# Attention output division: reciprocal of the row sums moved to the vector engine in quarters, with the GpSimd division shortened to three steps

A Trainium2 kernel in raw Bass, reviewed for correctness before it was run.

## The reference

~~~python
import numpy as np
import jax
import jax.numpy as jnp
def _softmax(x, axis=-1):
    return jax.nn.softmax(x, axis=axis)
def _gelu(x):
    return jax.nn.gelu(x, approximate=True)
def _silu(x):
    return jax.nn.silu(x)
def _sigmoid(x):
    return jax.nn.sigmoid(x)
def _layernorm(x, axis=-1, eps=1e-05):
    m = jnp.mean(x, axis=axis, keepdims=True)
    v = jnp.var(x, axis=axis, keepdims=True)
    return (x - m) / jnp.sqrt(v + eps)
def _scatter_add(tgt, idx, src, axis=0):
    return tgt.at[idx].add(src)
def _segment_sum(src, seg, n):
    return jax.ops.segment_sum(src, seg, n)
kernel_name = 'mk_flamingo_gated_d2_seqx_r4_c39691'
def setup_inputs(seed: int=0):
    np.random.seed(seed)
    _w = jnp.asarray
    def _rec_inputs():
        import jax
        import jax.numpy as jnp
        _rk = jax.random.key(seed)
        x = -0.000125 + 0.9999 * jax.random.normal(jax.random.fold_in(_rk, 1), (2, 512, 1024), jnp.float32)
        _lenS = 512 - jax.random.randint(jax.random.fold_in(_rk, 7), (2,), 0, max(1, 512 // 4) + 1, jnp.int32)
        _lenS2 = 1024 - jax.random.randint(jax.random.fold_in(_rk, 8), (2,), 0, max(1, 1024 // 4) + 1, jnp.int32)
        _ctx_4096P = jax.random.normal(jax.random.fold_in(_rk, 11), (2, 16, 1024), jnp.float32)
        _ctx_4096c = jax.random.dirichlet(jax.random.fold_in(_rk, 511), 0.3 * jnp.ones((16,), jnp.float32), (2, 1024))
        _ctx_4096t = jnp.einsum('bsk,bkd->bsd', _ctx_4096c, _ctx_4096P)
        _ctx_4096t = _ctx_4096t * jax.lax.rsqrt(jnp.mean(jnp.square(_ctx_4096t)) + 1e-12) * 0.953939
        ctx_4096 = -5.72187e-05 + 0.999849 * (_ctx_4096t + 0.3 * jax.random.normal(jax.random.fold_in(_rk, 611), (2, 1024, 1024), jnp.float32))
        _g = jax.random.normal(jax.random.fold_in(_rk, 9001), (2, 2), jnp.float32)
        _g = jnp.sign(_g) * jnp.maximum(jnp.abs(_g), 1.0) + (_g == 0) * 1.0
        g_xattn = _g[0]
        g_ffn = _g[1]
        return (x, ctx_4096, g_xattn, g_ffn)
    x, ctx_4096, g_xattn, g_ffn = _rec_inputs()
    def _L0_xattn_setup():
        import jax, jax.numpy as jnp
        import numpy as np
        QMIN = 0.0
        QMAX = 255.0
        def fake_quant(x, scale, zp):
            s = scale.reshape(())
            z = zp.reshape(())
            q = jnp.clip(jnp.round(x / s + z), QMIN, QMAX)
            return (q - z) * s
        key = jax.random.key(seed)
        k1, k2 = jax.random.split(key)
        B, M, K, N = (4, 512, 1024, 1024)
        x1 = jax.random.normal(k1, (B, M, K), dtype=jnp.float32)
        x2 = jax.random.normal(k2, (B, K, N), dtype=jnp.float32)
        x1_scale = jnp.full((1,), 8.0 / 255.0, dtype=jnp.float32)
        x1_zp = jnp.full((1,), 128.0, dtype=jnp.float32)
        x2_scale = jnp.full((1,), 8.0 / 255.0, dtype=jnp.float32)
        x2_zp = jnp.full((1,), 128.0, dtype=jnp.float32)
        return {'x1': x1, 'x2': x2, 'x1_scale': x1_scale, 'x1_zp': x1_zp, 'x2_scale': x2_scale, 'x2_zp': x2_zp}
    _L0_xattn_all = _L0_xattn_setup()
    _L0_xattn_in = {k: v for k, v in _L0_xattn_all.items() if k in ('x1_scale', 'x1_zp', 'x2_scale', 'x2_zp')}
    del _L0_xattn_all
    def _L0_ffn_setup():
        import jax, jax.numpy as jnp
        import numpy as np
        import math
        B, S, IN, OUT = (4, 512, 1024, 1024)
        E, R, K = (8, 64, 128)
        SCALE = 64.0 / 64.0
        MULTIPLIER = 1.0
        key = jax.random.key(seed)
        ks = jax.random.split(key, 6)
        return {'x': jax.random.normal(ks[0], (B, S, IN), jnp.float32), 'W_org': jax.random.normal(ks[1], (OUT, IN), jnp.float32) * 0.02, 'lora_down': jax.random.normal(ks[2], (E, IN, R), jnp.float32) * 0.02, 'lora_up': jax.random.normal(ks[3], (E, R, OUT), jnp.float32) * 0.02, 'lora_keys': jax.random.normal(ks[4], (E, K), jnp.float32), 'Wq': jax.random.normal(ks[5], (K, IN), jnp.float32) * 0.02}
    _L0_ffn_all = _L0_ffn_setup()
    _L0_ffn_in = {k: v for k, v in _L0_ffn_all.items() if k in ('W_org', 'lora_down', 'lora_up', 'lora_keys', 'Wq')}
    del _L0_ffn_all
    def _L1_xattn_setup():
        import jax, jax.numpy as jnp
        import numpy as np
        DIM = 1024
        NUM_HEADS = 32
        NUM_KV_HEADS = 8
        HEAD_DIM = DIM // NUM_HEADS
        KV_DIM = DIM // (NUM_HEADS // NUM_KV_HEADS)
        B, S = (1, 512)
        key = jax.random.key(seed)
        ks = jax.random.split(key, 7)
        w_scale = DIM ** (-0.5)
        return {'query': jax.random.normal(ks[0], (B, S, DIM), jnp.float32), 'key': jax.random.normal(ks[1], (B, S, DIM), jnp.float32), 'value': jax.random.normal(ks[2], (B, S, DIM), jnp.float32), 'Wq': jax.random.normal(ks[3], (DIM, DIM), jnp.float32) * w_scale, 'Wk': jax.random.normal(ks[4], (DIM, KV_DIM), jnp.float32) * w_scale, 'Wv': jax.random.normal(ks[5], (DIM, KV_DIM), jnp.float32) * w_scale, 'Wo': jax.random.normal(ks[6], (DIM, DIM), jnp.float32) * w_scale}
    _L1_xattn_all = _L1_xattn_setup()
    _L1_xattn_in = {k: v for k, v in _L1_xattn_all.items() if k in ('Wq', 'Wk', 'Wv', 'Wo')}
    del _L1_xattn_all
    def _L1_ffn_setup():
        import jax, jax.numpy as jnp
        import numpy as np
        B, S, D = (4, 512, 1024)
        NUM_EXPERTS, TOP_K = (3, 2)
        def _expert_outputs(h, w1, b1, w2, b2):
            pre = jnp.einsum('bsd,edf->ebsf', h, w1) + b1[:, None, None, :]
            act = jnp.stack([jnp.tanh(pre[0]), jax.nn.gelu(pre[1], approximate=False), jax.nn.silu(pre[2])])
            return jnp.einsum('ebsf,efd->ebsd', act, w2) + b2[:, None, None, :]
        key = jax.random.key(seed)
        ks = jax.random.split(key, 8)
        scale_in = 1.0 / np.sqrt(D)
        scale_gate = 1.0 / np.sqrt(D + 1)
        return {'h': jax.random.normal(ks[0], (B, S, D), dtype=jnp.float32), 'gate_w': jax.random.uniform(ks[1], (D + 1, NUM_EXPERTS), minval=-scale_gate, maxval=scale_gate, dtype=jnp.float32), 'gate_b': jnp.zeros((NUM_EXPERTS,), dtype=jnp.float32), 'w1': jax.random.uniform(ks[2], (NUM_EXPERTS, D, D), minval=-scale_in, maxval=scale_in, dtype=jnp.float32), 'b1': jnp.zeros((NUM_EXPERTS, D), dtype=jnp.float32), 'w2': jax.random.uniform(ks[3], (NUM_EXPERTS, D, D), minval=-scale_in, maxval=scale_in, dtype=jnp.float32), 'b2': jnp.zeros((NUM_EXPERTS, D), dtype=jnp.float32)}
    _L1_ffn_all = _L1_ffn_setup()
    _L1_ffn_in = {k: v for k, v in _L1_ffn_all.items() if k in ('gate_w', 'gate_b', 'w1', 'b1', 'w2', 'b2')}
    del _L1_ffn_all
    return {'x': x, 'ctx_4096': ctx_4096, 'g_xattn': g_xattn, 'g_ffn': g_ffn, 'L0_xattn_x1_scale': _L0_xattn_in['x1_scale'], 'L0_xattn_x1_zp': _L0_xattn_in['x1_zp'], 'L0_xattn_x2_scale': _L0_xattn_in['x2_scale'], 'L0_xattn_x2_zp': _L0_xattn_in['x2_zp'], 'L0_ffn_W_org': _L0_ffn_in['W_org'], 'L0_ffn_lora_down': _L0_ffn_in['lora_down'], 'L0_ffn_lora_up': _L0_ffn_in['lora_up'], 'L0_ffn_lora_keys': _L0_ffn_in['lora_keys'], 'L0_ffn_Wq': _L0_ffn_in['Wq'], 'L1_xattn_Wq': _L1_xattn_in['Wq'], 'L1_xattn_Wk': _L1_xattn_in['Wk'], 'L1_xattn_Wv': _L1_xattn_in['Wv'], 'L1_xattn_Wo': _L1_xattn_in['Wo'], 'L1_ffn_gate_w': _L1_ffn_in['gate_w'], 'L1_ffn_gate_b': _L1_ffn_in['gate_b'], 'L1_ffn_w1': _L1_ffn_in['w1'], 'L1_ffn_b1': _L1_ffn_in['b1'], 'L1_ffn_w2': _L1_ffn_in['w2'], 'L1_ffn_b2': _L1_ffn_in['b2']}
def reference(x, ctx_4096, g_xattn, g_ffn, L0_xattn_x1_scale, L0_xattn_x1_zp, L0_xattn_x2_scale, L0_xattn_x2_zp, L0_ffn_W_org, L0_ffn_lora_down, L0_ffn_lora_up, L0_ffn_lora_keys, L0_ffn_Wq, L1_xattn_Wq, L1_xattn_Wk, L1_xattn_Wv, L1_xattn_Wo, L1_ffn_gate_w, L1_ffn_gate_b, L1_ffn_w1, L1_ffn_b1, L1_ffn_w2, L1_ffn_b2):
    import jax
    import jax.numpy as jnp
    def _L0_xattn_ref(x1, x2, x1_scale, x1_zp, x2_scale, x2_zp):
        import jax, jax.numpy as jnp
        import numpy as np
        QMIN = 0.0
        QMAX = 255.0
        def fake_quant(x, scale, zp):
            s = scale.reshape(())
            z = zp.reshape(())
            q = jnp.clip(jnp.round(x / s + z), QMIN, QMAX)
            return (q - z) * s
        q1 = fake_quant(x1, x1_scale, x1_zp)
        q2 = fake_quant(x2, x2_scale, x2_zp)
        return jnp.matmul(q1, q2)
    def _L0_ffn_ref(x, W_org, lora_down, lora_up, lora_keys, Wq):
        import jax, jax.numpy as jnp
        import numpy as np
        import math
        B, S, IN, OUT = (4, 512, 1024, 1024)
        E, R, K = (8, 64, 128)
        SCALE = 64.0 / 64.0
        MULTIPLIER = 1.0
        base = jnp.einsum('bsi,oi->bso', x, W_org)
        q = jnp.einsum('bi,ki->bk', x.mean(axis=1), Wq)
        scores = jnp.einsum('bk,ek->be', q, lora_keys) / math.sqrt(K)
        coeffs = jax.nn.softmax(scores, axis=-1)
        h = jnp.einsum('bsi,eir->bser', x, lora_down)
        delta = jnp.einsum('be,bser,ero->bso', coeffs, h, lora_up)
        return base + delta * (SCALE * MULTIPLIER)
    def _L1_xattn_ref(query, key, value, Wq, Wk, Wv, Wo):
        import jax, jax.numpy as jnp
        import numpy as np
        DIM = 1024
        NUM_HEADS = 32
        NUM_KV_HEADS = 8
        HEAD_DIM = DIM // NUM_HEADS
        KV_DIM = DIM // (NUM_HEADS // NUM_KV_HEADS)
        B, S = (1, 512)
        b, sq, _ = query.shape
        _, sk, _ = key.shape
        rep = NUM_HEADS // NUM_KV_HEADS
        q = (query @ Wq).reshape(b, sq, NUM_HEADS, HEAD_DIM).transpose(0, 2, 1, 3)
        k = (key @ Wk).reshape(b, sk, NUM_KV_HEADS, HEAD_DIM).transpose(0, 2, 1, 3)
        v = (value @ Wv).reshape(b, sk, NUM_KV_HEADS, HEAD_DIM).transpose(0, 2, 1, 3)
        k = jnp.repeat(k, rep, axis=1)
        v = jnp.repeat(v, rep, axis=1)
        scale = HEAD_DIM ** (-0.5)
        scores = jnp.einsum('bhqd,bhkd->bhqk', q, k) * scale
        probs = jax.nn.softmax(scores, axis=-1)
        out = jnp.einsum('bhqk,bhkd->bhqd', probs, v)
        out = out.transpose(0, 2, 1, 3).reshape(b, sq, DIM)
        return out @ Wo
    def _L1_ffn_ref(h, gate_w, gate_b, w1, b1, w2, b2):
        import jax, jax.numpy as jnp
        import numpy as np
        B, S, D = (4, 512, 1024)
        NUM_EXPERTS, TOP_K = (3, 2)
        def _expert_outputs(h, w1, b1, w2, b2):
            pre = jnp.einsum('bsd,edf->ebsf', h, w1) + b1[:, None, None, :]
            act = jnp.stack([jnp.tanh(pre[0]), jax.nn.gelu(pre[1], approximate=False), jax.nn.silu(pre[2])])
            return jnp.einsum('ebsf,efd->ebsd', act, w2) + b2[:, None, None, :]
        b, s, d = h.shape
        vision_len = int(s * 0.3)
        text_strength = jnp.mean(jnp.abs(h[:, vision_len:, :]), axis=(1, 2), keepdims=True)
        vision_strength = jnp.mean(jnp.abs(h[:, :vision_len, :]), axis=(1, 2), keepdims=True)
        modality_ratio = text_strength / (vision_strength + 1e-08)
        modality_ratio = jnp.broadcast_to(modality_ratio, (b, s, 1))
        router_input = jnp.concatenate([h, modality_ratio], axis=-1)
        gate_logits = router_input @ gate_w + gate_b
        gate_scores = jax.nn.softmax(gate_logits, axis=-1)
        top_val, top_idx = jax.lax.top_k(gate_scores, TOP_K)
        top_val = top_val / (jnp.sum(top_val, axis=-1, keepdims=True) + 1e-08)
        expert_out = _expert_outputs(h, w1, b1, w2, b2)
        moe_out = jnp.zeros_like(h)
        batch_idx = jnp.arange(b)
        for i in range(TOP_K):
            j = top_idx[:, 0, i]
            out_i = expert_out[j, batch_idx]
            moe_out = moe_out + top_val[..., i:i + 1] * out_i
        return moe_out
    x = x + jnp.tanh(g_xattn[0]) * _L0_xattn_ref(_layernorm(x, axis=-1), ctx_4096, L0_xattn_x1_scale, L0_xattn_x1_zp, L0_xattn_x2_scale, L0_xattn_x2_zp)
    x = x + jnp.tanh(g_ffn[0]) * _L0_ffn_ref(_layernorm(x, axis=-1), L0_ffn_W_org, L0_ffn_lora_down, L0_ffn_lora_up, L0_ffn_lora_keys, L0_ffn_Wq)
    x = x + jnp.tanh(g_xattn[1]) * _L1_xattn_ref(_layernorm(x, axis=-1), ctx_4096, ctx_4096, L1_xattn_Wq, L1_xattn_Wk, L1_xattn_Wv, L1_xattn_Wo)
    x = x + jnp.tanh(g_ffn[1]) * _L1_ffn_ref(_layernorm(x, axis=-1), L1_ffn_gate_w, L1_ffn_gate_b, L1_ffn_w1, L1_ffn_b1, L1_ffn_w2, L1_ffn_b2)
    return x
_drawn_inputs = setup_inputs
def setup_inputs(seed=0):
    import zlib
    import numpy as np
    out = dict(_drawn_inputs(seed))
    spreads = {'g_ffn': (-1.0, 0.6),
     'L1_ffn_gate_b': (0.0, 0.8),
     'L1_ffn_b1': (0.0, 0.8),
     'L1_ffn_b2': (0.0, 2.0)}
    factors = {'L0_ffn_lora_down': 8.0,
     'L0_ffn_lora_up': 8.0,
     'L0_ffn_lora_keys': 8.0,
     'L0_ffn_Wq': 8.0,
     'L1_xattn_Wq': 6.585,
     'L1_xattn_Wk': 6.633,
     'L1_ffn_gate_w': 8.0,
     'L1_ffn_w1': 8.0,
     'L1_ffn_w2': 8.0}
    for name, (base, spread) in spreads.items():
        noise = np.random.default_rng([zlib.crc32(name.encode()), seed]).standard_normal(out[name].shape)
        drawn = base * np.exp(spread * noise) if base else spread * noise
        out[name] = jnp.asarray(drawn.astype(out[name].dtype))
    for name, factor in factors.items():
        out[name] = (out[name] * factor).astype(out[name].dtype)
    return out
~~~

## The kernel before

This version passed the check below.

Parts that the change does not touch are left out, as marked.

~~~python
from contextlib import ExitStack
import numpy as np
import concourse.bass as bass
from concourse import mybir
F32 = mybir.dt.float32
BF16 = mybir.dt.bfloat16
I32 = mybir.dt.int32
ALU = mybir.AluOpType
ACT = mybir.ActivationFunctionType
AX = mybir.AxisListType
P = 128
B, S, D = 2, 512, 1024
SC = 1024
KT = D // P
TT = B * S // P
TB = S // P
HALF = 512
E_LORA, R_LORA, K_LORA = 8, 64, 128
ER = E_LORA * R_LORA
JT = ER // P
HEADS, KV_HEADS, HD = 32, 8, 32
REP = HEADS // KV_HEADS
KVD = KV_HEADS * HD
GROUPS = B * KV_HEADS
STEPS = REP * SC // P
EXPERTS, TOPK = 3, 2
VISION = int(S * 0.3)
MAGIC = 1.5 * 2.0 ** 23
MID = 128.0
QMAX = 255.0
EPS = 1e-5
WT_LAYOUT = [("kv", 4), ("down", 4), ("org", 8), ("up", 4), ("q", 8), ("o", 8)]
N_WT = sum(n for _, n in WT_LAYOUT)
WT_AT = {name: sum(n for _, n in WT_LAYOUT[:i]) for i, (name, _) in enumerate(WT_LAYOUT)}
SC_S1, SC_Z1, SC_S2, SC_Z2, SC_GX, SC_GF, SC_GB, SC_GL = 0, 1, 2, 3, 4, 6, 8, 11
N_SC = 14
RT_READ = 5 + 2 * B
O_STEPS = 7
RT_SHIFTED = RT_READ + 2
def ds(i, n):
    return bass.ds(i * n, n)
def per_tile(v):
    return v[:, :].rearrange("p (k n) -> p k n", k=KT)
def xt_tile(xt, t, i):
    return per_tile(xt)[:, 4 * i:4 * i + 4, ds(t, P)]
def build(nc, x, ctx_nat, ctx_t, wts, lora_q, lora_keys, scalars, gate_w, w1, b1, w2, b2, out):
    with ExitStack() as ctx:
        def sb(name, shape, dt):
            return ctx.enter_context(nc.sbuf_tensor(name, shape, dt))
        def sem(name):
            return ctx.enter_context(nc.semaphore(name))
        X = sb("X", [P, TT * D], F32)
        XTh = sb("XTh", [P, KT * TT * P], BF16)
        XTl = sb("XTl", [P, KT * TT * P], BF16)
        R = [sb(f"R{i}", [P, KT * D], BF16) for i in range(6)]
        V = sb("V", [P, B * KT * KVD], F32)
        stage_w = [sb(f"stage_w{i}", [P, D], F32) for i in range(2)]
        stage_c = [sb(f"stage_c{i}", [P, D], F32) for i in range(2)]
        xn = [sb(f"xn{i}", [P, D], F32) for i in range(2)]
        identf = sb("identf", [P, P], F32)
        identb = sb("identb", [P, P], BF16)
        onesf = sb("onesf", [P, P], F32)
        onesb = sb("onesb", [P, P], BF16)
        zero = sb("zero", [P, 1], F32)
        two = sb("two", [P, 1], F32)
        minus_one = sb("minus_one", [P, 1], F32)
        sc = sb("sc", [P, N_SC], F32)
        rs1 = sb("rs1", [P, 1], F32)
        rs2 = sb("rs2", [P, 1], F32)
        tg = sb("tg", [P, 4], F32)
        qc = sb("qc", [P, 8], F32)
        stats = [sb(f"stats{i}", [P, 2, 6], F32) for i in range(2)]
        mv = [sb(f"mv{i}", [P, 2], F32) for i in range(2)]
        lnv = [sb(f"lnv{i}", [P, 6], F32) for i in range(2)]
        carrier = sb("carrier", [P, 1], F32)
        rterm = sb("rterm", [P, TT], F32)
        msum = sb("msum", [P, 2, B * KT], F32)
        mean = sb("mean", [P, B, KT], F32)
        lq = sb("lq", [P, B], F32)
        keys = sb("keys", [P, E_LORA], F32)
        coef = sb("coef", [1, 4, B * E_LORA], F32)
# ... lines 82 to 91 left out
        AM = sb("AM", [P, 2, TT], F32)
        AS = sb("AS", [P, 2, B], F32)
        rt = sb("rt", [P, 8], F32)
        rb = sb("rb", [P, B, EXPERTS], F32)
        L = sb("L", [P, TT, EXPERTS], F32)
        G = sb("G", [P, TT, EXPERTS], F32)
        rv = sb("rv", [P, 9, TT], F32)
        TV = sb("TV", [P, TOPK * TT], F32)
# ... lines 100 to 107 left out
        XQ = XTl
        kb_h = xn[0][:, :].bitcast(BF16)
        kb_l = xn[1][:, :].bitcast(BF16)
        CB = V[:, KT * KVD:].rearrange("p (b n) -> p b n", b=B)
# ... lines 112 to 114 left out
        LQW = R[5][:, 0:2 * KT * P].bitcast(F32)
# ... lines 116 to 118 left out
        PB = [R[i // 2][:, :].bitcast(F32)[:, (i % 2) * REP * S:(i % 2 + 1) * REP * S] for i in range(4)]
        QS = [R[5][:, i * REP * S:(i + 1) * REP * S] for i in range(2)]
        KS = [R[5][:, 2 * REP * S + i * SC:2 * REP * S + (i + 1) * SC] for i in range(2)]
        at = 2 * REP * S + 2 * SC
        VS = [R[5][:, at + i * 2 * KT * HD:at + (i + 1) * 2 * KT * HD].bitcast(F32) for i in range(2)]
        PS = [R[4][:, :].bitcast(F32)[:, i * REP * S:(i + 1) * REP * S] for i in range(2)]
# ... lines 125 to 131 left out
        bank = [ctx.enter_context(nc.psum_tensor(f"bank{i}", [P, HALF], F32)) for i in range(8)]
        bank_b = [b[:, :].bitcast(BF16) for b in bank]
        k_scr = nc.dram_tensor("k_scr", [B, 2, KVD, SC], BF16, kind="Internal").ap()
        q_scr = nc.dram_tensor("q_scr", [KT, B, 2, P, S], BF16, kind="Internal").ap()
# ... lines 136 to 186 left out
        q_out = [sem(f"q_out{i}") for i in range(4)]
        ones_row = sem("ones_row")
        qk_in = [sem(f"qk_in{i}") for i in range(2)]
        vs_done = sem("vs_done")
        s_mm = sem("s_mm")
        s_max = sem("s_max")
        nm_step = sem("nm_step")
        nm_turned = sem("nm_turned")
        nm_row = sem("nm_row")
        st_mm = sem("st_mm")
        exp_done = sem("exp_done")
        pv_mm = sem("pv_mm")
        p_add = sem("p_add")
        one_mm = sem("one_mm")
        o_out = sem("o_out")
        o_step = sem("o_step")
        abs_done = sem("abs_done")
        lg_mm = sem("lg_mm")
        as_mm = sem("as_mm")
        am_done = sem("am_done")
        rt_step = sem("rt_step")
        rt_exp = sem("rt_exp")
        idx_done = sem("idx_done")
        a_mm = sem("a_mm")
        act_done = sem("act_done")
        e_hi = sem("e_hi")
        e_lo = sem("e_lo")
        b2_in = sem("b2_in")
        b_mm = sem("b_mm")
        eo_done = sem("eo_done")
        x_fin = sem("x_fin")
        x_out = sem("x_out")
        block = ctx.enter_context(nc.Block())
        N_CONST = 5
        W_O_END = N_WT
        @block.sync
        def _(sp):
            sp.dma_start(sc[:, :], scalars.to_broadcast([P, N_SC])).then_inc(const_in, 16)
            sp.dma_start(keys[:, :], lora_keys).then_inc(const_in, 16)
            sp.dma_start(gwf[:, :], gate_w).then_inc(const_in, 16)
            sp.dma_start(b1t[:, :], b1).then_inc(const_in, 16)
            def load_weights(first, count):
                for n in range(first, first + count):
                    if n >= 2:
                        sp.wait_ge(wt_done, n - 1)
# ... lines 232 to 284 left out
            for kv in range(1, KV_HEADS):
                for b in range(B):
                    sp.wait_ge(st_mm, STEPS * (2 * kv + b - 1))
                    group_in(kv, b)
            sp.wait_ge(idx_done, 1)
            reg = sp.alloc_register("expert_sp")
            with sp.Fori(0, B * TOPK) as s:
# ... lines 292 to 294 left out
                    n = W_O_END + 2 * KT * s + c
                    sp.wait_ge(wt_done, n - 1)
                    sp.dma_start(stage_w[c % 2][:, :], w1[bass.ds(e, 1), c].rearrange("o p n -> (o p) n")).then_inc(w_in[c % 2], 16)
                sp.wait_ge(eo_done, 2 * TB * s + 1)
                sp.dma_start(b2b[:, :], b2[bass.ds(e, 1), :].to_broadcast([P, D])).then_inc(b2_in, 16)
                for c in range(KT):
                    n = W_O_END + 2 * KT * s + KT + c
                    sp.wait_ge(wt_done, n - 1)
                    sp.dma_start(stage_w[c % 2][:, :], w2[bass.ds(e, 1), c].rearrange("o p n -> (o p) n")).then_inc(w_in[c % 2], 16)
            sp.wait_ge(x_out, 16 * TT)
        @block.gpsimd
        def _(pool):
            pool.memset(zero[:, :], 0.0).then_inc(made, 1)
            pool.memset(identf[:, :], 0.0).then_inc(made, 1)
            pool.memset(onesf[:, :], 1.0).then_inc(made, 1)
            pool.memset(two[:, :], 2.0).then_inc(made, 1)
            pool.memset(minus_one[:, :], -1.0).then_inc(made, 1)
            pool.wait_ge(made, 5)
            pool.affine_select(out=identf[:, :], in_=identf[:, :], compare_op=ALU.not_equal, fill=1.0, base=0,
                               pattern=[[-1, P]], channel_multiplier=1).then_inc(made, 1)
            def split(n, stage, hi, lo):
                pool.wait_ge(w_in[stage], 16 * ((n - stage) // 2 + 1) if isinstance(n, int) else 8 * n - 8 * stage + 16)
                pool.tensor_tensor(hi, stage_w[stage][:, :], zero[:, :].to_broadcast([P, D]), ALU.add).then_inc(wt_hi, 1)
                pool.wait_ge(wt_hi, n + 1)
                pool.tensor_tensor(lo, stage_w[stage][:, :], hi, ALU.subtract).then_inc(wt_done, 1)
            def split_group(name, hi, lo):
                first, count = WT_AT[name], dict(WT_LAYOUT)[name]
                with pool.Fori(0, count // 2) as i:
                    for j in range(2):
                        at_col = bass.ds(i * (2 * D) + j * D, D)
                        split(first + 2 * i + j, j, hi[:, at_col], lo[:, at_col])
            split_group("kv", kv_h, kv_l)
            split_group("down", down_h, down_l)
            pool.wait_ge(kv_mm, 2)
            split_group("org", org_h, org_l)
            split_group("up", up_h, up_l)
            pool.wait_ge(h_mm, B * JT)
            pool.wait_ge(lq_mm, 1)
            split_group("q", q_h, q_l)
            pool.wait_ge(nat_mm, 2 * TT)
            split_group("o", o_h, o_l)
            def stage_values(g):
                if g >= 2:
                    pool.wait_ge(pv_mm, KT * (g - 1))
                kv, b = divmod(g, B)
                src = V[:, b * KT * KVD:(b + 1) * KT * KVD].rearrange("p (t n) -> p t n", t=KT)
                pool.tensor_copy(VS[b].rearrange("p (t n) -> p t n", t=KT), src[:, :, ds(kv, HD)]).then_inc(vs_done, 1)
            def everywhere(c):
                return c[:, :].to_broadcast([P, S])
            def divide(g, first, end):
                kv, b = divmod(g, B)
                cols = slice(kv * D + b * S, kv * D + (b + 1) * S)
                steps = ((rec, p_sum, everywhere(minus_one), ALU.pow),
                         (onat, p_sum, rec, ALU.mult),
                         (onat, everywhere(two), onat, ALU.subtract),
                         (rec, rec, onat, ALU.mult),
                         (onat, o_raw, rec, ALU.mult),
                         (XTh[:, cols], onat, everywhere(zero), ALU.add),
                         (XTl[:, cols], onat, XTh[:, cols], ALU.subtract))
                if first == 0:
                    pool.wait_ge(o_out, 2 * (g + 1))
                for i in range(first, end):
                    out_i, in0, in1, op = steps[i]
                    if g + i > 0:
                        pool.wait_ge(o_step, O_STEPS * g + i)
                    pool.tensor_tensor(out_i, in0, in1, op).then_inc(o_step, 1)
            pool.wait_ge(q_mm, B * KT)
            stage_values(0)
            stage_values(1)
            for g in range(GROUPS):
                for j in range(KT // 2):
                    pool.wait_ge(exp_done, STEPS * g + 2 * REP * (j + 1))
                    if 4 * g + j >= 2:
                        pool.wait_ge(one_mm, 4 * g + j - 1)
                    pool.tensor_tensor(PS[j % 2], PB[2 * j % 4], PB[2 * j % 4 + 1], ALU.add).then_inc(p_add, 1)
                    if j == 0 and 1 <= g < GROUPS - 1:
                        stage_values(g + 1)
                    if g > 0:
                        divide(g - 1, 2 * j, min(2 * j + 2, O_STEPS))
            divide(GROUPS - 1, 0, O_STEPS)
            pool.wait_ge(idx_done, 1)
            with pool.Fori(0, B * TOPK) as s:
                pool.wait_ge(a_mm, KT * s + 1)
                for c in range(KT):
                    cols = slice(c * D, (c + 1) * D)
                    split(W_O_END + 2 * KT * s + c, c % 2, w1_h[:, cols], w1_l[:, cols])
                pool.wait_ge(b_mm, TB * s + 1)
                for c in range(KT):
                    cols = slice(c * D, (c + 1) * D)
                    split(W_O_END + 2 * KT * s + KT + c, c % 2, w2_h[:, cols], w2_l[:, cols])
        @block.tensor
        def _(pe):
            for counted in (a_mm, b_mm):
                pe.sem_inc(counted, 1)
            pe.wait_ge(madeb, 2)
            def triple(outs, ah, al, bh, bl, first, last):
                for a, bs in ((ah, bh), (ah, bl), (al, bh)):
                    for o, m in zip(outs, bs):
                        mm = pe.matmul(o, a, m, start=first and a is ah and bs is bh,
                                       stop=last and a is al)
                return mm
            def kv_tile(k, first):
                def c(t, n0, n):
                    return t[:, bass.ds(k * D + n0, n)] if not isinstance(k, int) else t[:, k * D + n0:k * D + n0 + n]
                def w(t, n0, n):
                    return t[:, bass.ds(k * HALF + n0, n)] if not isinstance(k, int) else t[:, k * HALF + n0:k * HALF + n0 + n]
                for m in range(2):
                    for a, r in ((kv_h, ct_h), (kv_h, ct_l), (kv_l, ct_h)):
                        for h in range(2):
                            mm = pe.matmul(bank[2 * m + h][:, :], w(a, m * P, P), c(r, h * HALF, HALF),
                                           start=first and a is kv_h and r is ct_h, stop=False, skip_group_check=True)
                for t in range(KT):
                    for a, r in ((ct_h, kv_h), (ct_h, kv_l), (ct_l, kv_h)):
# ... lines 408 to 550 left out
            def score_step(g, n):
                h, qt, kh, par = n // 8, n // 2 % 4, n % 2, g % 2
                if STEPS * g + n >= 2:
                    pe.wait_ge(s_max, STEPS * g + n - 1)
                pe.matmul(bank[n % 2][:, :], QS[par][0:96, h * S + qt * P:h * S + (qt + 1) * P],
                          KS[par][0:96, kh * HALF:(kh + 1) * HALF], start=True, stop=True).then_inc(s_mm, 1)
            def max_row(g, h):
# ... lines 558 to 562 left out
                mm.then_inc(nm_turned, 1)
            def over_keys(out_bank, weights, probs, first, last):
                for h in range(REP):
                    mm = pe.matmul(out_bank[h * HD:(h + 1) * HD, :], weights, probs[:, h * S:(h + 1) * S],
                                   start=first, stop=last)
                return mm
            def weigh(g, kt):
                pe.wait_ge(exp_done, STEPS * g + REP * (kt + 1))
                if kt == 0:
                    pe.wait_ge(vs_done, g + 1)
                    if g >= 2:
                        pe.wait_ge(o_out, 2 * (g - 1))
                over_keys(bank[5 + 2 * (g % 2)], VS[g % 2][:, kt * HD:(kt + 1) * HD], PB[kt % 4], kt == 0,
                          kt == KT - 1).then_inc(pv_mm, 1)
            def total(g, j):
                pe.wait_ge(p_add, 4 * g + j + 1)
                if j == 0 and g > 0:
                    pe.wait_ge(o_out, 2 * g)
                over_keys(bank[6], onesf[:, 0:HD], PS[j % 2], j == 0, j == KT // 2 - 1).then_inc(one_mm, 1)
            def loaded(g):
                pe.wait_ge(qk_in[g % 2], 96 * (g // 2 + 1))
            def group(g):
                for t in range(STEPS):
# ... lines 586 to 593 left out
                    if STEPS * g + t >= 2:
                        pe.wait_ge(exp_done, STEPS * g + t - 1)
                    pe.matmul(bank[2 + t % 2][:, :], KS[g % 2][0:98, kt * P:(kt + 1) * P],
                              QS[g % 2][0:98, h * S:(h + 1) * S], start=True, stop=True).then_inc(st_mm, 1)
# ... lines 598 to 616 left out
            total(GROUPS - 1, KT // 2 - 1)
            pe.wait_ge(o_step, O_STEPS * GROUPS)
            pe.wait_ge(wt_done, N_WT)
            token_phase(2 * TT, o_h, o_l, False)
# ... lines 621 to 660 left out
        def _(act):
# ... lines 662 to 699 left out
            def normalise(n, t, par, sums):
# ... lines 701 to 706 left out
                for i in range(2):
                    act.activation(xt_tile(XTh, t, i), bank[4 + i][:, :].rearrange("p (k n) -> p k n", k=4),
                                   ACT.Copy).then_inc(t_hi, 1)
            def normalise_all(n0, sums):
# ... lines 711 to 721 left out
                act.activation(HT_h[:, j * D + b * S:j * D + (b + 1) * S], bank[u % 4][:, :], ACT.Copy,
                               scale=cvec[:, u:u + 1]).then_inc(h_hi, 1)
            normalise_all(TT, False)
            act.wait_ge(nat_mm, 2 * TT)
            with act.Fori(0, B) as b:
                for c in range(KT):
                    act.wait_ge(q_mm, KT * b + (c + 1))
                    act.wait_ge(q_out[c % 4], 64 * b + (1 + 32 * (c // 4)))
                    act.activation(qb_h[:, (c % 4) * S:(c % 4 + 1) * S], bank[c % 4][:, :], ACT.Copy).then_inc(q_hi, 1)
            def row_out(g, h):
                act.wait_ge(nm_turned, REP * g + h + 1)
                act.activation(QS[g % 2][96:98, h * S:(h + 1) * S], bank_b[4][96:98, 0:S], ACT.Copy).then_inc(nm_row, 1)
            def outputs_out(g):
                act.wait_ge(one_mm, 4 * (g + 1))
                if g > 0:
                    act.wait_ge(o_step, O_STEPS * (g - 1) + 5)
                act.activation(o_raw, bank[5 + 2 * (g % 2)][:, :], ACT.Copy).then_inc(o_out, 1)
                act.activation(p_sum, bank[6][:, :], ACT.Copy).then_inc(o_out, 1)
            def exp_group(g):
                for t in range(STEPS):
                    kt, h = divmod(t, REP)
                    act.wait_ge(st_mm, STEPS * g + t + 1)
                    if h == 0 and KT * g + kt >= 4:
                        act.wait_ge(pv_mm, KT * g + kt - 3)
                        act.wait_ge(p_add, (KT * g + kt - 4) // 2 + 1)
                    act.activation(PB[kt % 4][:, h * S:(h + 1) * S], bank[2 + t % 2][:, :], ACT.Exp,
                                   scale=float(HD) ** -0.5).then_inc(exp_done, 1)
                    if g + 1 < GROUPS and t % 8 == 6:
                        row_out(g + 1, t // 8)
                    if g > 0 and t == 9:
                        outputs_out(g - 1)
            act.wait_ge(q_mm, B * KT)
            for h in range(REP):
                row_out(0, h)
            act.wait_ge(nat_mm, 2 * TT)
            for g in range(GROUPS):
                exp_group(g)
            outputs_out(GROUPS - 1)
            normalise_all(2 * TT, True)
            act.wait_ge(rt_step, RT_SHIFTED)
# ... lines 762 to 768 left out
                    for e, func in enumerate((ACT.Tanh, ACT.Gelu, ACT.Silu)):
                        with act.If_eq(reg, e):
                            for f in range(KT):
                                act.wait_ge(a_mm, KT * s + (f + 2))
                                act.wait_ge(e_lo, KT * s + 1)
                                act.activation(hid[:, f * S:(f + 1) * S], bank[f % 4][:, :], func,
                                               bias=b1t[:, e * KT + f:e * KT + f + 1]).then_inc(act_done, 1)
                for i in range(TB):
                    act.wait_ge(x_fin, 4 * TB * b + (2 * TB + 2 * (i + 1) + 1))
                    t = b * TB + i
                    act.dma_start(out[bass.ds(t, 1)].rearrange("o p n -> (o p) n"), X[:, ds(t, D)]).then_inc(x_out, 16)
        @block.vector
        def _(dve):
            for counted in (q_lo, eo_done, e_lo, x_fin):
                dve.sem_inc(counted, 1)
            dve.wait_ge(made, 6)
            dve.tensor_copy(identb[:, :], identf[:, :]).then_inc(madeb, 1)
            dve.tensor_copy(onesb[:, :], onesf[:, :]).then_inc(madeb, 1)
            dve.wait_ge(const_in, 64)
            dve.reciprocal(rs1[:, :], sc[:, SC_S1:SC_S1 + 1]).then_inc(qc_step, 1)
            dve.reciprocal(rs2[:, :], sc[:, SC_S2:SC_S2 + 1]).then_inc(qc_step, 1)
            dve.tensor_copy(gwh[:, :], gwf[:, :]).then_inc(qc_step, 1)
            dve.wait_ge(qc_step, 3)
            dve.tensor_tensor(gwl[:, :], gwf[:, :], gwh[:, :], ALU.subtract).then_inc(qc_step, 1)
            dve.wait_ge(tg_done, 1)
            dve.tensor_tensor(qc[:, 0:1], sc[:, SC_S1:SC_S1 + 1], sc[:, SC_S2:SC_S2 + 1], ALU.mult).then_inc(qc_step, 1)
            dve.tensor_scalar(qc[:, 1:2], sc[:, SC_Z1:SC_Z1 + 1], -1.0, MID, ALU.mult, ALU.add).then_inc(qc_step, 1)
            dve.tensor_scalar(qc[:, 2:3], sc[:, SC_Z2:SC_Z2 + 1], -1.0, MID, ALU.mult, ALU.add).then_inc(qc_step, 1)
            dve.wait_ge(qc_step, 7)
            dve.tensor_scalar(qc[:, 6:7], qc[:, 0:1], tg[:, 0:1], None, ALU.mult).then_inc(qc_step, 1)
            dve.tensor_scalar(qc[:, 5:6], qc[:, 1:2], float(D), None, ALU.mult).then_inc(qc_step, 1)
# ... lines 800 to 802 left out
            def chunk_lo(n, k):
                dve.wait_ge(c_act, n + 1)
                cols = slice(k * D, (k + 1) * D)
                dve.tensor_tensor(ct_l[:, cols], stage_c[n % 2][:, :], ct_h[:, cols], ALU.subtract).then_inc(c_done, 1)
            for k in range(KT):
                chunk_lo(k, k)
            def carry_wait():
                dve.memset(carrier[:, :], 0.0)
            def normalise(n, xt, par, free):
# ... lines 812 to 818 left out
                dve.wait_ge(ln_step, 8 * n + 3)
                dve.tensor_scalar(v[:, 0:1], mv[par][:, 1:2], EPS, None, ALU.add).then_inc(ln_step, 1)
                dve.wait_ge(ln_sd, n + 1)
                dve.reciprocal(v[:, 2:3], v[:, 1:2]).then_inc(ln_step, 1)
                dve.wait_ge(ln_step, 8 * n + 5)
                dve.scalar_tensor_tensor(out=v[:, 3:4], in0=v[:, 2:3], scalar=v[:, 2:3], in1=v[:, 0:1],
                                         op0=ALU.mult, op1=ALU.mult).then_inc(ln_step, 1)
                dve.wait_ge(ln_step, 8 * n + 6)
                dve.tensor_scalar(v[:, 4:5], v[:, 3:4], -0.5, 1.5, ALU.mult, ALU.add).then_inc(ln_step, 1)
                dve.wait_ge(ln_step, 8 * n + 7)
                dve.tensor_tensor(v[:, 5:6], v[:, 4:5], v[:, 2:3], ALU.mult).then_inc(ln_step, 1)
# ... lines 830 to 833 left out
            def clip_round(buf, dst, clip, n, done):
                dve.tensor_scalar(buf, buf, 0.0, QMAX, ALU.max, ALU.min).then_inc(clip, 1)
                dve.wait_ge(clip, n + 1)
                dve.tensor_scalar(dst, buf, MAGIC, MAGIC + MID, ALU.add, ALU.subtract).then_inc(done, 1)
            for t in range(TT):
                dve.wait_ge(x_in[t], 16)
# ... lines 840 to 843 left out
            def kv_out(b):
# ... lines 845 to 848 left out
                for i in range(4):
                    dve.wait_ge(k_hi, 4 * b + i + 1)
                    cols = slice(i * HALF, (i + 1) * HALF)
                    dve.tensor_tensor(kb_l[:, cols], bank[i][:, :], kb_h[:, cols], ALU.subtract).then_inc(k_lo, 1)
            kv_out(0)
            for n in range(KT, 3 * KT):
# ... lines 855 to 858 left out
            dve.wait_ge(qc_step, 11)
            dve.tensor_scalar(rterm[:, :], bank[3][:, 0:TT], qc[:, 5:6], qc[:, 4:5], ALU.add, ALU.mult).then_inc(rterm_done, 1)
            for b in range(B):
                dve.wait_ge(cs_mm, b + 1)
# ... lines 863 to 867 left out
            def lo_parts(n, t):
                for i in range(2):
                    dve.wait_ge(t_hi, 2 * n + (i + 1))
                    dve.tensor_tensor(xt_tile(XTl, t, i), bank[4 + i][:, :].rearrange("p (k n) -> p k n", k=4),
                                      xt_tile(XTh, t, i), ALU.subtract).then_inc(t_lo, 1)
            dve.wait_ge(rterm_done, 1)
            dve.wait_ge(cb_done, 4)
            dve.wait_ge(k_out, 32)
            for t in range(TT):
                xt = X[:, t * D:(t + 1) * D]
                dve.scalar_tensor_tensor(out=xt, in0=xt, scalar=rterm[:, t:t + 1], in1=CB[:, t // TB, :],
                                         op0=ALU.add, op1=ALU.add).then_inc(x_pre, 1)
                dve.wait_ge(x_pre, t + 1)
                dve.wait_ge(nat_mm, t + 1)
                for h in range(2):
                    xh = X[:, t * D + h * HALF:t * D + (h + 1) * HALF]
                    dve.scalar_tensor_tensor(out=xh, in0=bank[2 * (t % 2) + h][:, :], scalar=qc[:, 6:7], in1=xh,
                                             op0=ALU.mult, op1=ALU.add).then_inc(x_up, 1)
                dve.wait_ge(x_up, 2 * (t + 1))
                normalise(TT + t, lambda h, t=t: X[:, t * D + (h or 0) * HALF:t * D + ((h or 0) + 1) * HALF] if h is not None
                          else X[:, t * D:(t + 1) * D], t % 2, lambda t=t: dve.wait_ge(turned, t - 1) if t >= 2 else None)
                lo_parts(t, t)
            for part, src in enumerate((XTh, XTl)):
                for b in range(B):
                    dve.tensor_reduce(msum[:, part, b * KT:(b + 1) * KT],
                                      src[:, :].rearrange("p (k n) -> p k n", k=KT)[:, :, b * S:(b + 1) * S],
                                      AX.X, ALU.add).then_inc(mean_step, 1)
                    if part == 0 and b == 0:
                        dve.wait_ge(t_lo, 2 * TT)
            dve.wait_ge(mean_step, 2 * B)
            dve.tensor_tensor(msum[:, 0, :], msum[:, 0, :], msum[:, 1, :], ALU.add).then_inc(mean_step, 1)
            dve.wait_ge(mean_step, 2 * B + 1)
            dve.tensor_scalar(mean[:, :, :].rearrange("p b k -> p (b k)"), msum[:, 0, :], 1.0 / S, None,
# ... lines 901 to 910 left out
            dve.wait_ge(co_step, 2)
            dve.tensor_tensor(c3[2], s5, over_e(0), ALU.subtract).then_inc(co_step, 1)
            dve.wait_ge(co_exp, 1)
            dve.tensor_reduce(coefs[0:1, B:2 * B], c3[1], AX.X, ALU.add).then_inc(co_step, 1)
            dve.wait_ge(co_step, 4)
            dve.reciprocal(coefs[0:1, 2 * B:3 * B], coefs[0:1, B:2 * B]).then_inc(co_step, 1)
            dve.wait_ge(co_step, 5)
            dve.tensor_tensor(c3[3], c3[1], over_e(2 * B), ALU.mult).then_inc(co_step, 1)
# ... lines 919 to 923 left out
            for u in range(B * JT):
                b, j = divmod(u, JT)
                cols = slice(j * D + b * S, j * D + (b + 1) * S)
                dve.wait_ge(h_hi, u + 1)
                dve.scalar_tensor_tensor(out=HT_l[:, cols], in0=bank[u % 4][:, :], scalar=cvec[:, u:u + 1],
                                         in1=HT_h[:, cols], op0=ALU.mult, op1=ALU.subtract).then_inc(h_lo, 1)
            def token_phase(m0, gain, sums):
                with dve.Fori(0, TT // 2) as i:
                    for j in range(2):
                        t, m = 2 * i + j, 2 * i + (m0 + j)
                        dve.wait_ge(nat_mm, m + 1)
                        for h in range(2):
                            xh = X[:, bass.ds(t * D + h * HALF, HALF)]
                            dve.scalar_tensor_tensor(out=xh, in0=bank[2 * j + h][:, :], scalar=gain, in1=xh,
                                                     op0=ALU.mult, op1=ALU.add).then_inc(x_up, 1)
                        dve.wait_ge(x_up, 2 * (m + 1))
                        def free(m=m, t=t):
                            dve.wait_ge(turned, m - 1)
                            if sums:
                                dve.wait_ge(abs_done, t + 1)
                        normalise(m + TT, lambda h, t=t: X[:, bass.ds(t * D, D)] if h is None
                                  else X[:, bass.ds(t * D + h * HALF, HALF)], j, free)
                        lo_parts(m, t)
            dve.wait_ge(k_out, 64)
            token_phase(TT, tg[:, 2:3], False)
            with dve.Fori(0, B) as b:
                for c in range(KT):
                    cols = slice((c % 4) * S, (c % 4 + 1) * S)
                    dve.wait_ge(q_hi, KT * b + (c + 1))
                    dve.tensor_tensor(qb_l[:, cols], bank[c % 4][:, :], qb_h[:, cols], ALU.subtract).then_inc(q_lo, 1)
            dve.wait_ge(q_mm, B * KT)
            for par in range(2):
                dve.memset(KS[par][96:98, :], 1.0).then_inc(ones_row, 1)
            for g in range(GROUPS):
                for h in range(REP):
                    u = REP * g + h
                    for n in range(8 * h, 8 * h + 8):
                        dve.wait_ge(s_mm, STEPS * g + n + 1)
                        dve.tensor_reduce(mxp[:, h % 2, n // 2 % 4, n % 2:n % 2 + 1], bank[n % 2][:, :], AX.X,
                                          ALU.max).then_inc(s_max, 1)
                    dve.wait_ge(s_max, STEPS * g + 8 * h + 8)
                    dve.tensor_tensor(mxc[:, h % 2, :], mxp[:, h % 2, :, 0], mxp[:, h % 2, :, 1], ALU.max).then_inc(nm_step, 1)
                    if u >= 2:
                        dve.wait_ge(nm_turned, u - 1)
                    dve.wait_ge(nm_step, 3 * u + 1)
                    dve.tensor_scalar(nm[:, h % 2, :, 0], mxc[:, h % 2, :], -1.0, None, ALU.mult).then_inc(nm_step, 1)
                    dve.wait_ge(nm_step, 3 * u + 2)
                    dve.scalar_tensor_tensor(out=nm[:, h % 2, :, 1], in0=mxc[:, h % 2, :], scalar=-1.0,
                                             in1=nm[:, h % 2, :, 0], op0=ALU.mult, op1=ALU.subtract).then_inc(nm_step, 1)
            token_phase(2 * TT, tg[:, 1:2], True)
            dve.wait_ge(abs_done, 1 + TT)
            dve.memset(AM[:, 0, :], 0.0).then_inc(am_done, 1)
            dve.wait_ge(am_done, 1)
            dve.tensor_copy(AM[:, 0, 0:TT:TB], rowabs[:, 0:TT:TB]).then_inc(am_done, 1)
            dve.tensor_copy(AM[0:VISION - P, 0, 1:TT:TB], rowabs[0:VISION - P, 1:TT:TB]).then_inc(am_done, 1)
            dve.wait_ge(am_done, 3)
            dve.tensor_tensor(AM[:, 1, :], rowabs[:, :], AM[:, 0, :], ALU.subtract).then_inc(am_done, 1)
            done = [0]
            def nxt(instruction, after=None):
                instruction.then_inc(rt_step, 1)
                done[0] += 1
                dve.wait_ge(rt_step, done[0])
            dve.wait_ge(as_mm, 1)
            nxt(dve.tensor_reduce(AS[:, :, :].rearrange("p a b -> p (a b)"),
                                  bank[1][:, 0:2 * TT].rearrange("p (a t) -> p a t", t=TB), AX.X, ALU.add))
            nxt(dve.tensor_scalar(rt[:, 0:2], AS[:, 0, :], 1.0 / (VISION * D), 1e-8, ALU.mult, ALU.add))
            nxt(dve.reciprocal(rt[:, 2:4], rt[:, 0:2]))
            nxt(dve.tensor_scalar(rt[:, 4:6], AS[:, 1, :], 1.0 / ((S - VISION) * D), None, ALU.mult))
            nxt(dve.tensor_tensor(rt[:, 6:8], rt[:, 4:6], rt[:, 2:4], ALU.mult))
            for b in range(B):
                nxt(dve.scalar_tensor_tensor(out=rb[:, b, :], in0=sc[:, SC_GL:SC_GL + EXPERTS], scalar=rt[:, 6 + b:7 + b],
                                             in1=sc[:, SC_GB:SC_GB + EXPERTS], op0=ALU.mult, op1=ALU.add))
            dve.wait_ge(lg_mm, 1)
            for b in range(B):
                nxt(dve.tensor_tensor(L[:, b * TB:(b + 1) * TB, :],
                                      bank[0][:, b * TB * EXPERTS:(b + 1) * TB * EXPERTS].rearrange("p (t e) -> p t e", e=EXPERTS),
                                      rb[:, b:b + 1, :].to_broadcast([P, TB, EXPERTS]), ALU.add))
            assert done[0] == RT_READ
            def over_experts(v):
                return v.rearrange("p (t o) -> p t o", o=1).to_broadcast([P, TT, EXPERTS])
            nxt(dve.tensor_reduce(rv[:, 0, :], L[:, :, :], AX.X, ALU.max))
            nxt(dve.tensor_tensor(L[:, :, :], L[:, :, :], over_experts(rv[:, 0, :]), ALU.subtract))
# ... lines 1006 to 1034 left out
            with dve.Fori(0, B) as b:
                with dve.Fori(0, TOPK) as j:
                    s = b * TOPK + j
                    for f in range(KT):
                        cols = slice(f * S, (f + 1) * S)
                        dve.wait_ge(act_done, KT * s + (f + 2))
                        dve.tensor_copy(HT_h[:, cols], hid[:, cols]).then_inc(e_hi, 1)
                        dve.wait_ge(e_hi, KT * s + (f + 1))
                        dve.tensor_tensor(HT_l[:, cols], hid[:, cols], HT_h[:, cols], ALU.subtract).then_inc(e_lo, 1)
                    dve.wait_ge(b2_in, 16 * s + 16)
                    dve.wait_ge(x_fin, 2 * TB * s + 1)
                    for i in range(TB):
                        dve.wait_ge(b_mm, TB * s + (i + 2))
                        t = b * TB + i
                        for h in range(2):
                            hc = slice(h * HALF, (h + 1) * HALF)
                            xh = X[:, bass.ds(t * D + h * HALF, HALF)]
                            dve.tensor_tensor(eo[h], bank[4 + 2 * (i % 2) + h][:, :], b2b[:, hc], ALU.add).then_inc(eo_done, 1)
                            dve.wait_ge(eo_done, 2 * TB * s + (2 * i + h + 2))
                            dve.scalar_tensor_tensor(out=xh, in0=eo[h], scalar=TV[:, bass.ds(j * TT + t, 1)], in1=xh,
                                                     op0=ALU.mult, op1=ALU.add).then_inc(x_fin, 1)
    return nc
_SHAPES = {"x": (TT, P, D), "ctx_nat": (B, KT, P, D), "ctx_t": (B, KT, P, SC), "wts": (N_WT, P, D),
           "lora_q": (P, KT * P), "lora_keys": (P, E_LORA), "scalars": (1, N_SC), "gate_w": (P, KT * EXPERTS),
           "w1": (EXPERTS, KT, P, D), "b1": (P, EXPERTS * KT), "w2": (EXPERTS, KT, P, D), "b2": (EXPERTS, D)}
def kernel(**a):
# ... lines 1061 to 1090 left out
    args = [nc.dram_tensor(f"{k}_in", _SHAPES[k], F32, kind="ExternalInput").ap() for k in _SHAPES]
    args.append(nc.dram_tensor("y_out", (TT, P, D), F32, kind="ExternalOutput").ap())
# ... lines 1093 to 1096 left out
~~~

## The change

The change takes the inversion of the softmax row sums off GpSimd, where it was a `pow` followed by a Newton correction, and gives it to the vector engine as four quarter-width `reciprocal` calls between the score maxima. GpSimd keeps the multiply by `rec` and the split into `XTh` and `XTl`, run once per group after that group's probability sums. A new semaphore `rec_done` hands `rec` over, and the constants `two` and `minus_one` go away.

~~~diff
--- before.py
+++ after.py
@@ -34,9 +34,9 @@
 WT_AT = {name: sum(n for _, n in WT_LAYOUT[:i]) for i, (name, _) in enumerate(WT_LAYOUT)}
 SC_S1, SC_Z1, SC_S2, SC_Z2, SC_GX, SC_GF, SC_GB, SC_GL = 0, 1, 2, 3, 4, 6, 8, 11
 N_SC = 14
 RT_READ = 5 + 2 * B
-O_STEPS = 7
+O_STEPS = 3
 RT_SHIFTED = RT_READ + 2
 def ds(i, n):
     return bass.ds(i * n, n)
 def per_tile(v):
@@ -61,10 +61,8 @@
         identb = sb("identb", [P, P], BF16)
         onesf = sb("onesf", [P, P], F32)
         onesb = sb("onesb", [P, P], BF16)
         zero = sb("zero", [P, 1], F32)
-        two = sb("two", [P, 1], F32)
-        minus_one = sb("minus_one", [P, 1], F32)
         sc = sb("sc", [P, N_SC], F32)
         rs1 = sb("rs1", [P, 1], F32)
         rs2 = sb("rs2", [P, 1], F32)
         tg = sb("tg", [P, 4], F32)
@@ -198,8 +196,9 @@
         pv_mm = sem("pv_mm")
         p_add = sem("p_add")
         one_mm = sem("one_mm")
         o_out = sem("o_out")
+        rec_done = sem("rec_done")
         o_step = sem("o_step")
         abs_done = sem("abs_done")
         lg_mm = sem("lg_mm")
         as_mm = sem("as_mm")
@@ -306,11 +305,9 @@
         def _(pool):
             pool.memset(zero[:, :], 0.0).then_inc(made, 1)
             pool.memset(identf[:, :], 0.0).then_inc(made, 1)
             pool.memset(onesf[:, :], 1.0).then_inc(made, 1)
-            pool.memset(two[:, :], 2.0).then_inc(made, 1)
-            pool.memset(minus_one[:, :], -1.0).then_inc(made, 1)
-            pool.wait_ge(made, 5)
+            pool.wait_ge(made, 3)
             pool.affine_select(out=identf[:, :], in_=identf[:, :], compare_op=ALU.not_equal, fill=1.0, base=0,
                                pattern=[[-1, P]], channel_multiplier=1).then_inc(made, 1)
             def split(n, stage, hi, lo):
                 pool.wait_ge(w_in[stage], 16 * ((n - stage) // 2 + 1) if isinstance(n, int) else 8 * n - 8 * stage + 16)
@@ -338,27 +335,17 @@
                     pool.wait_ge(pv_mm, KT * (g - 1))
                 kv, b = divmod(g, B)
                 src = V[:, b * KT * KVD:(b + 1) * KT * KVD].rearrange("p (t n) -> p t n", t=KT)
                 pool.tensor_copy(VS[b].rearrange("p (t n) -> p t n", t=KT), src[:, :, ds(kv, HD)]).then_inc(vs_done, 1)
-            def everywhere(c):
-                return c[:, :].to_broadcast([P, S])
-            def divide(g, first, end):
+            def divide(g):
                 kv, b = divmod(g, B)
                 cols = slice(kv * D + b * S, kv * D + (b + 1) * S)
-                steps = ((rec, p_sum, everywhere(minus_one), ALU.pow),
-                         (onat, p_sum, rec, ALU.mult),
-                         (onat, everywhere(two), onat, ALU.subtract),
-                         (rec, rec, onat, ALU.mult),
-                         (onat, o_raw, rec, ALU.mult),
-                         (XTh[:, cols], onat, everywhere(zero), ALU.add),
-                         (XTl[:, cols], onat, XTh[:, cols], ALU.subtract))
-                if first == 0:
-                    pool.wait_ge(o_out, 2 * (g + 1))
-                for i in range(first, end):
-                    out_i, in0, in1, op = steps[i]
-                    if g + i > 0:
-                        pool.wait_ge(o_step, O_STEPS * g + i)
-                    pool.tensor_tensor(out_i, in0, in1, op).then_inc(o_step, 1)
+                pool.wait_ge(rec_done, 4 * (g + 1))
+                pool.tensor_tensor(onat, o_raw, rec, ALU.mult).then_inc(o_step, 1)
+                pool.wait_ge(o_step, O_STEPS * g + 1)
+                pool.tensor_tensor(XTh[:, cols], onat, zero[:, :].to_broadcast([P, S]), ALU.add).then_inc(o_step, 1)
+                pool.wait_ge(o_step, O_STEPS * g + 2)
+                pool.tensor_tensor(XTl[:, cols], onat, XTh[:, cols], ALU.subtract).then_inc(o_step, 1)
             pool.wait_ge(q_mm, B * KT)
             stage_values(0)
             stage_values(1)
             for g in range(GROUPS):
@@ -368,11 +355,11 @@
                         pool.wait_ge(one_mm, 4 * g + j - 1)
                     pool.tensor_tensor(PS[j % 2], PB[2 * j % 4], PB[2 * j % 4 + 1], ALU.add).then_inc(p_add, 1)
                     if j == 0 and 1 <= g < GROUPS - 1:
                         stage_values(g + 1)
-                    if g > 0:
-                        divide(g - 1, 2 * j, min(2 * j + 2, O_STEPS))
-            divide(GROUPS - 1, 0, O_STEPS)
+                if g > 0:
+                    divide(g - 1)
+            divide(GROUPS - 1)
             pool.wait_ge(idx_done, 1)
             with pool.Fori(0, B * TOPK) as s:
                 pool.wait_ge(a_mm, KT * s + 1)
                 for c in range(KT):
@@ -733,9 +720,9 @@
                 act.activation(QS[g % 2][96:98, h * S:(h + 1) * S], bank_b[4][96:98, 0:S], ACT.Copy).then_inc(nm_row, 1)
             def outputs_out(g):
                 act.wait_ge(one_mm, 4 * (g + 1))
                 if g > 0:
-                    act.wait_ge(o_step, O_STEPS * (g - 1) + 5)
+                    act.wait_ge(o_step, O_STEPS * (g - 1) + 1)
                 act.activation(o_raw, bank[5 + 2 * (g % 2)][:, :], ACT.Copy).then_inc(o_out, 1)
                 act.activation(p_sum, bank[6][:, :], ACT.Copy).then_inc(o_out, 1)
             def exp_group(g):
                 for t in range(STEPS):
@@ -780,9 +767,9 @@
         @block.vector
         def _(dve):
             for counted in (q_lo, eo_done, e_lo, x_fin):
                 dve.sem_inc(counted, 1)
-            dve.wait_ge(made, 6)
+            dve.wait_ge(made, 4)
             dve.tensor_copy(identb[:, :], identf[:, :]).then_inc(madeb, 1)
             dve.tensor_copy(onesb[:, :], onesf[:, :]).then_inc(madeb, 1)
             dve.wait_ge(const_in, 64)
             dve.reciprocal(rs1[:, :], sc[:, SC_S1:SC_S1 + 1]).then_inc(qc_step, 1)
@@ -953,15 +940,24 @@
                     dve.tensor_tensor(qb_l[:, cols], bank[c % 4][:, :], qb_h[:, cols], ALU.subtract).then_inc(q_lo, 1)
             dve.wait_ge(q_mm, B * KT)
             for par in range(2):
                 dve.memset(KS[par][96:98, :], 1.0).then_inc(ones_row, 1)
+            def invert(g, quarter):
+                cols = slice(quarter * S // 4, (quarter + 1) * S // 4)
+                if quarter == 0:
+                    dve.wait_ge(o_out, 2 * (g + 1))
+                    if g > 0:
+                        dve.wait_ge(o_step, O_STEPS * (g - 1) + 1)
+                dve.reciprocal(rec[:, cols], p_sum[:, cols]).then_inc(rec_done, 1)
             for g in range(GROUPS):
                 for h in range(REP):
                     u = REP * g + h
                     for n in range(8 * h, 8 * h + 8):
                         dve.wait_ge(s_mm, STEPS * g + n + 1)
                         dve.tensor_reduce(mxp[:, h % 2, n // 2 % 4, n % 2:n % 2 + 1], bank[n % 2][:, :], AX.X,
                                           ALU.max).then_inc(s_max, 1)
+                        if g >= 2 and n >= STEPS // 2 and n % 4 == 2:
+                            invert(g - 2, n // 4 - 4)
                     dve.wait_ge(s_max, STEPS * g + 8 * h + 8)
                     dve.tensor_tensor(mxc[:, h % 2, :], mxp[:, h % 2, :, 0], mxp[:, h % 2, :, 1], ALU.max).then_inc(nm_step, 1)
                     if u >= 2:
                         dve.wait_ge(nm_turned, u - 1)
@@ -969,8 +965,11 @@
                     dve.tensor_scalar(nm[:, h % 2, :, 0], mxc[:, h % 2, :], -1.0, None, ALU.mult).then_inc(nm_step, 1)
                     dve.wait_ge(nm_step, 3 * u + 2)
                     dve.scalar_tensor_tensor(out=nm[:, h % 2, :, 1], in0=mxc[:, h % 2, :], scalar=-1.0,
                                              in1=nm[:, h % 2, :, 0], op0=ALU.mult, op1=ALU.subtract).then_inc(nm_step, 1)
+            for g in (GROUPS - 2, GROUPS - 1):
+                for quarter in range(4):
+                    invert(g, quarter)
             token_phase(2 * TT, tg[:, 1:2], True)
             dve.wait_ge(abs_done, 1 + TT)
             dve.memset(AM[:, 0, :], 0.0).then_inc(am_done, 1)
             dve.wait_ge(am_done, 1)
~~~

## The check

The check is the build for the chip, then a run in the instruction-level simulator with its race detector on. The run must end, and the outputs must be finite and agree with the reference within bounds. The ways it can end:

A. it passes
B. a data race: two accesses to the same memory (SBUF, PSUM or DRAM) that nothing orders, a PSUM bank conflict among them
C. a semaphore race: a wait that different increments can meet, or an increment or clear that is not ordered with a wait and can change what the wait sees
D. deadlock or hang: instructions wait on each other for ever, whether the build finds the cycle, the simulator stops, or the run times out
E. NaN or inf turns up in an output or on the way
F. wrong values: finite, but they differ from the reference by more than the check allows
G. a read of memory that was never written or still holds another tile's data, or an access out of bounds
H. the build refuses the kernel: no space, an operand or instruction that the hardware rules do not allow, or a check of the builder such as low-precision accumulation
I. the chip stops the program with an error

## The review, before the run

**Counts.** `made` now reaches 3 memsets plus one `affine_select`, which is 4. The waits are 3 and 4, so they match in the visible code. `STEPS` is 32. `n >= 16 and n % 4 == 2` gives n = 18, 22, 26, 30, and `n // 4 - 4` gives quarters 0 to 3. DVE groups 2..15 invert 0..13 and the tail inverts 14 and 15. That makes 64 increments of `rec_done`, and the last wait is 4·16 = 64. `o_step` ends at 3·16 = 48, which is what PE's `O_STEPS * GROUPS` asks for.

**p_sum and o_raw.** ACT writes both, and `invert(g, 0)` waits `o_out >= 2 * (g + 1)`. Pool reads `o_raw` only after `rec_done`, so it inherits that order through DVE. ACT overwrites both after `o_step >= 3(g-1)+1`. That is the first step of `divide(g-1)`, which had itself waited for all four inversions of g-1. Safe.

**rec.** DVE rewrites it after `o_step >= 3(g-1)+1`, when Pool's only reader of it has finished. Later quarters follow the same wait. Safe.

**Deadlock.** DVE at n = 18 of group G waits for `outputs_out(G-2)`, which ACT runs at t = 9 of `exp_group(G-1)`. The reduction for n = 18 precedes the wait, so PE can still issue score 20. The `row_out` points at t = 6, 14, 22, 30 indicate that scores run about level with t, so ACT is past t = 9 by then.

`divide(G-2)` sits at the end of Pool's iteration G-1. It needs the inversion finished at n = 30 of DVE group G. `row_out(G, 3)` at t = 30 already forces DVE past n = 31 of that group. In the tail, inversion 14, `divide(14)`, `outputs_out(15)`, inversion 15 and `divide(15)` form a chain with no cycle.

**Semaphore order.** `rec_done` is raised only by DVE, `o_out` only by ACT and `o_step` only by Pool, each in program order. No wait can be met by the wrong increment.

**Numerics and bounds.** Quarters are 128 columns of a 512-column tile. All 128 partitions of `p_sum` are written by the four 32-row head outputs. A direct reciprocal replaces the corrected `pow`, and the sums are positive. No PSUM access is added.

**onat, the least trusted place.** The old code waited `o_step >= O_STEPS * g + i` even for i = 0 when g > 0. The new first step waits only for `rec_done`:
`pool.tensor_tensor(onat, o_raw, rec, ALU.mult)`
The last step of the previous divide reads the same buffer:
`pool.tensor_tensor(XTl[:, cols], onat, XTh[:, cols], ALU.subtract)`

For middle groups the p_adds of the next iteration lie between the two. The wait on `one_mm` for j = 3 passes through PE back to a later Pool p_add, so the old read is known to be complete.

At the end, `divide(14)` and `divide(15)` are adjacent. `rec_done >= 64` leads back only to `o_step >= 43`, the first step of `divide(14)`. Pool itself has waited for 44. Nothing waits for 45, the increment of the `XTl` subtract that reads `onat`. The overwrite of `onat` in `divide(15)` therefore has only Pool's program order against that read.

On the chip each Q7 core serves its own partitions in order, so the values should survive (the Trainium skill, "GPSIMD Engine Reference"). The question is whether the race detector accepts program order for a write after a read on one engine. This kernel elsewhere does not lean on it. It waits `am_done` between a memset and an overlapping copy on DVE, and DVE-only scratch such as `eo` and `mxc` alternates buffers. No visible line shows such an unguarded adjacent pair passing. One wait for `O_STEPS * g` at the start of `divide` would close it.

**Not visible.** The aliases of `rec` and `onat` are hidden. Earlier users of any shared region are ordered through the `o_out` chain. Later ones are ordered through PE's wait for 48.

Chances: A 44%, B 46%, C 2%, D 4%, E 1%, F 1%, G 1%, H 1%, I 0%.

Forecast: B

## The result

The version failed with a data race.

~~~text
RaceCondition: Single-core race (core 0)
WRITE(xn1) without proper synchronization with prior op READ(xn1) which is Pool instruction #208, but this WRITE is only synchronized with Pool instructions through #207.
Prior Instruction I-1119 :  PL TensorTensor wait:S[o_step]>=44 out=[dt.bfloat16@XTl_set+7168:[[8192, 128], [1, 512]]] in=[dt.float32@xn1_set+512:[[1024, 128], [1, 512]], dt.bfloat16@XTh_set+7168:[[8192, 128], [1, 512]]] op=AluOpType.subtract  update:S[o_step]++1
Current Instruction I-1121 :  PL TensorTensor wait:S[rec_done]>=64 out=[dt.float32@xn1_set+512:[[1024, 128], [1, 512]]] in=[dt.float32@xn0_set:[[1024, 128], [1, 512]], dt.float32@xn1_set:[[1024, 128], [1, 512]]] op=AluOpType.mult  update:S[o_step]++1
~~~

## The repair

A later version passed the same check. Against the failing version:

~~~diff
--- before.py
+++ after.py
@@ -333,18 +333,20 @@
             def stage_values(g):
                 if g >= 2:
                     pool.wait_ge(pv_mm, KT * (g - 1))
                 kv, b = divmod(g, B)
                 src = V[:, b * KT * KVD:(b + 1) * KT * KVD].rearrange("p (t n) -> p t n", t=KT)
                 pool.tensor_copy(VS[b].rearrange("p (t n) -> p t n", t=KT), src[:, :, ds(kv, HD)]).then_inc(vs_done, 1)
             def divide(g):
                 kv, b = divmod(g, B)
                 cols = slice(kv * D + b * S, kv * D + (b + 1) * S)
+                if g > 0:
+                    pool.wait_ge(o_step, O_STEPS * g)
                 pool.wait_ge(rec_done, 4 * (g + 1))
                 pool.tensor_tensor(onat, o_raw, rec, ALU.mult).then_inc(o_step, 1)
                 pool.wait_ge(o_step, O_STEPS * g + 1)
                 pool.tensor_tensor(XTh[:, cols], onat, zero[:, :].to_broadcast([P, S]), ALU.add).then_inc(o_step, 1)
                 pool.wait_ge(o_step, O_STEPS * g + 2)
                 pool.tensor_tensor(XTl[:, cols], onat, XTh[:, cols], ALU.subtract).then_inc(o_step, 1)
             pool.wait_ge(q_mm, B * KT)
             stage_values(0)
             stage_values(1)
~~~

## Why

**The fault.** The shortened division lost the wait at the start of each group after the first. The old loop had
`if g + i > 0:`
`pool.wait_ge(o_step, O_STEPS * g + i)`
so for i = 0 and g > 0 it first waited for the previous group's whole chain. The new `divide` starts with
`pool.wait_ge(rec_done, 4 * (g + 1))`
`pool.tensor_tensor(onat, o_raw, rec, ALU.mult).then_inc(o_step, 1)`
and no longer asks for the previous group's last step. That last step,
`pool.tensor_tensor(XTl[:, cols], onat, XTh[:, cols], ALU.subtract).then_inc(o_step, 1)`,
reads the one `onat` buffer that the multiply overwrites.

**Which trip.** The prior instruction writes `XTl_set+7168`. With `cols` starting at `kv * D + b * S`, 7168 = 7·1024 + 0, so kv = 7, b = 0 and g = 14. It waits for `o_step` 44 = 3·14 + 2, which fits the third step of `divide(14)`. The current instruction waits for `rec_done` 64 = 4·(15 + 1), so it is the first step of `divide(15)`. Both name `xn1_set+512`, which is `onat`.

**What the second one knows.** `rec_done` 64 comes from DVE's `invert(15, ...)`, which waited for `o_step` 3·14 + 1 = 43 and for `o_out` 32. The `o_out` path through ACT carries another `o_step` 43. It also carries, through `one_mm` 64 and PE, `p_add` 64, which Pool issued before `divide(14)`. Pool's own last `o_step` wait was 44, the increment of the `XTh` step. The subtract raises `o_step` to 45, and no wait on any of these paths asks for 45. This agrees with the message: ordered through #207, while the read is #208. That #207 is the `XTh` step is inferred from the count.

**Why only the end is exposed.** For middle groups, `divide(g - 1)` closes one Pool iteration and `divide(g)` closes the next. Between them Pool waits on `one_mm`. In iteration G, j = 3 waits for 4G + 2, which PE's `total` raises only after `p_add` 4G + 2, a Pool addition issued after the earlier divide. Those pairs are covered by accident. `divide(14)` and the trailing `divide(GROUPS - 1)` have nothing between them. The run reported this last pair.

**The repair.** The two added lines are one guard:
`if g > 0:`
`pool.wait_ge(o_step, O_STEPS * g)`
For g = 15 it waits for 45, the increment carried by the subtract itself. Only Pool raises `o_step`, one step at a time, so no other instruction can meet the wait early. The read is then complete before the overwrite starts, which is a real ordering and not a silencing of the checker. For g = 1 to 14 the wait restates an order that already held by the count above. No other line changed, and the version passed. The DVE quarters, `rec_done`, the `made` counts and the direct reciprocal were therefore not at fault under this check.

**Not settled.** A guard on the final call alone should suffice by the same count; that was not run.

## On a chip

Probably no harm, though this was not run on a chip. The Trainium skill's "GPSIMD Engine Reference" says each Q7 core serves its own 16 partitions of every instruction and starts the next one when its share of the last is done; its stale-data hazard is for partitions written by a different core. Here the read and the overwrite of `onat` cover the same partitions elementwise, so each core would read before it overwrites. That is inferred from the page and the code, not measured.

## The review in hindsight

The review was right, and it named the exact pair. The deciding step was counting what the new first wait proves: "`rec_done >= 64` leads back only to `o_step >= 43`", Pool's own 44, and "Nothing waits for 45". Comparing this with the old `if g + i > 0:` wait pointed to the lost edge, and the middle groups were closed by a line of code rather than by assumption.

Two limits remain. The forecast was close, 46% against 44% for a pass, because the review did not know whether the checker takes program order on one engine as enough for a write after a read. The message settles that for this pair: Pool's program order did not count.

The supporting remark that `eo` "alternates buffers" is also incomplete. Alternation alone does not order the reuse. What does is the `eo_done` wait on the other half's add, issued after the earlier read.

## What to carry to other kernels

When a chain of steps is rewritten and its first wait is replaced by a wait on another engine's semaphore, trace that semaphore back and see which increment of the old chain it proves; here it proved 43, and Pool's own wait proved 44, while the last reader raised 45. Check reuse of a single scratch buffer at the loop's end separately, since trailing calls can lose the intervening waits that protect the middle trips. The race detector did not accept Pool's program order for this write after a read: check that an explicit drain stands between the two, or that a wait reaches the last reader's own increment or, as in the middle groups, that of a later compute instruction on the same engine.
